# A change to a kernel

A Trainium2 kernel in raw Bass. Each change is traced through the code before it is run; then its result is given, and at the end why.

## The inputs

From the reference program:

~~~python
kernel_name = 'mk_seq_postln_d2_jaxref_r8_29ec37'
~~~

The reference program's inputs, by name, type and shape:

~~~text
L0_attn_resid_pre: float32 [8, 256, 128]
L0_attn_W_Q: float32 [16, 128, 64]
L0_attn_b_Q: float32 [16, 64]
L0_attn_W_K: float32 [16, 128, 64]
L0_attn_b_K: float32 [16, 64]
L0_attn_W_V: float32 [16, 128, 64]
L0_attn_b_V: float32 [16, 64]
L0_attn_W_O: float32 [16, 64, 128]
L0_attn_b_O: float32 [128]
L0_attn_ln1_w: float32 [128]
L0_attn_ln1_b: float32 [128]
L0_attn_ln2_w: float32 [128]
L0_attn_ln2_b: float32 [128]
L0_ffn_Wr: float32 [128, 16]
L0_ffn_br: float32 [16]
L0_ffn_W1: float32 [16, 128, 256]
L0_ffn_b1: float32 [16, 256]
L0_ffn_W2: float32 [16, 256, 128]
L0_ffn_b2: float32 [16, 128]
L1_attn_W1: float32 [1, 128]
L1_attn_b1: float32 [128]
L1_attn_W2: float32 [256, 128]
L1_ffn_wqkv: float32 [2, 128, 1536]
L1_ffn_q_scale: float32 [2, 64]
L1_ffn_k_scale: float32 [2, 64]
L1_ffn_wo: float32 [2, 512, 128]
L1_ffn_ln_g: float32 [2, 128]
L1_ffn_ln_b: float32 [2, 128]
L1_ffn_w1: float32 [2, 128, 682]
L1_ffn_b1: float32 [2, 682]
L1_ffn_w2: float32 [2, 341, 128]
L1_ffn_b2: float32 [2, 128]
~~~

## The kernel

This version passes the check below. Parts that the changes do not touch are left out, as marked.

~~~python
import concourse.bass as bass
from concourse import mybir
from contextlib import ExitStack
F32 = mybir.dt.float32
BF16 = mybir.dt.bfloat16
I32 = mybir.dt.int32
ALU = mybir.AluOpType
ACT = mybir.ActivationFunctionType
AX = mybir.AxisListType
P = 128
D = 128
B, S = 8, 256
TB = S // P
NT = B * TB
CH = 4
NC = NT // CH
EPS = 1e-5
H0, DH = 16, 64
PAIRS0 = H0 // 2
SLOTS = B * PAIRS0
# ... lines 21 to 26 stand in the diff
HID = 341
FCH = [(0, 128), (128, 128), (256, HID - 256)]
SCRATCH = 11264
NEG = -1e30
R_BQ, R_BK, R_BV, R_BO, R_LN1W, R_LN1B, R_CB1 = 0, 8, 16, 24, 25, 26, 27
R_B1, R_LV = 28, 60
LV = 8
FREE = 1
def build_program(nc, A, out):
    with ExitStack() as ctx:
        def sb(name, shape, dt=F32):
            return ctx.enter_context(nc.sbuf_tensor(name, shape, dt))
        def sem(name):
            return ctx.enter_context(nc.semaphore(name))
        psum = ctx.enter_context(nc.psum_tensor("psum", [P, 8, 512], F32))
        def bank(k):
            return psum[:, k, :]
        ident = sb("ident", [P, P])
        identb = sb("identb", [P, P], BF16)
        causal = sb("causal", [P, P])
        band0 = sb("band0", [P, 2, P], BF16)
        band1 = sb("band1", [P, 2, 192], BF16)
        shift = sb("shift", [P, P])
# ... lines 50 to 55 stand in the diff
        bo_all = sb("bo_all", [P, D])
        w_qkv0 = sb("w_qkv0", [P, PAIRS0, WCOLS])
        w_o0 = sb("w_o0", [P, PAIRS0, D])
        ln2w = sb("ln2w", [P, D])
        ln2b = sb("ln2b", [P, D])
        w_r = sb("w_r", [P, NE])
        br = sb("br", [P, NE])
        b2e = sb("b2e", [NE, D])
        w1c = sb("w1c", [P, D])
        w2c = sb("w2c", [P, 2, D])
        wqkv1 = sb("wqkv1", [P, 3 * INNER])
        wo1 = sb("wo1", [P, PAIRS1, D])
        wf1 = sb("wf1", [P, 2 * HID])
        wf2 = sb("wf2", [P, 3, D])
# ... lines 70 to 74 left out
        stream = sb("stream", [P, 3 * NT, D])
        x3 = stream[:, 0:NT, :]
        acc = stream[:, NT:2 * NT, :]
        x0 = stream[:, 2 * NT:3 * NT, :]
# ... lines 79 to 96 left out
        def from_big(*dims):
            return carve(0, dims)
        def from_scratch(*dims):
            return carve(1, dims)
        xT = sb("xT", [P, NT * P])
        comb = sb("comb", [P, NT, NE])
# ... lines 103 to 106 left out
        x_in = sem("x_in")
        w_in = sem("w_in")
        rows_zero = sem("rows_zero")
        rows_in = [sem(f"rows_in{i}") for i in range(2)]
        qkv_in, wo_in, bias_in = sem("qkv_in"), sem("wo_in"), sem("bias_in")
        const_ready = sem("const_ready")
        vec_ps = sem("vec_ps")
        vec_ready = sem("vec_ready")
        bo_ps = sem("bo_ps")
        phase_done = sem("phase_done")
# ... lines 117 to 123 left out
        a_var, a_rstd, a_xn, a_tr, a_xt = (sem(f"a_{n}") for n in ("var", "rstd", "xn", "tr", "xt"))
        xn = x3
        bv_wide = acc[:, 0:PAIRS0, :]
        bv_ready = sem("bv_ready")
        bo_ready = sem("bo_ready")
# ... lines 129 to 132 left out
        vS = [from_scratch(TB, P) for i in range(2)]
        pr = [from_scratch(TB, 2, S) for i in range(2)]
        pt = [from_scratch(TB * S) for i in range(2)]
        mx = from_scratch(4)
# ... lines 137 to 142 stand in the diff
                                    "pt0", "pt1", "z", "zsb"))
        def score_bank(s, t):
            return bank(2 * s + t)
        def slot_live(g):
            return not isinstance(g, int) or 0 <= g < SLOTS
        def later(count):
            return not isinstance(count, int) or count > 0
        def run_slots(eng, slot):
            full = (2, SLOTS - 4)
            for g in range(-3, full[0]):
                slot(g, g % 2, g // 2)
            with eng.Fori(0, (full[1] - full[0]) // 2) as i:
                for s in range(2):
                    slot(i * 2 + (full[0] + s), s, i + full[0] // 2)
            for g in range(full[1], SLOTS):
                slot(g, g % 2, g // 2)
        at[1] = 0
        mid = [from_scratch(CH, D) for i in range(2)]
        uC = [from_scratch(CH, D) for i in range(2)]
        lg = from_scratch(NT, NE)
        ex = from_scratch(NT, NE)
        rmax = from_scratch(NT)
        rsum = from_scratch(NT)
        m8 = from_scratch(NT, 8)
        top2 = from_scratch(NT, 8)
# ... lines 168 to 183 stand in the diff
        x2 = [from_big(TB, D) for _ in range(4)]
        sqj = two(from_big, TB, D)
        ssq = two(from_big, TB)
        mq = two(from_big, TB)
        rn = two(from_big, TB)
        nrm = two(from_big, TB, D)
        xnT = [from_big(2 * S) for _ in range(4)]
        rel = two(from_big, TB * S)
        zb = two(from_big, S)
        az = two(from_big, S)
        sp = two(from_big, S)
        (e_var, e_rstd, e_x2, e_ssq, e_mq, e_rn, e_nrm, e_xnps, e_xn, e_sim, e_rel, e_ctr, e_zb, e_log, e_sp,
         e_o, e_y, e_yvar, e_yrstd, e_x3) = (sem(f"e_{n}") for n in (
# ... lines 197 to 231 left out
        (f_xc, f_xT, f_hT, f_qk, f_sq, f_rot, f_add, f_ss, f_rk, f_kn, f_rq, f_rq8, f_vps, f_v, f_tr, f_trs,
         f_s, f_nb, f_e, f_p, f_t, f_pt0, f_pt1, f_z, f_zsb, f_wo, f_xm, f_sh, f_var, f_rstd, f_hn,
         f_h2ps, f_h2, f_g, f_a, f_gl, f_hg, f_w2, f_x, f_zero, f_wqk, f_wv, f_wwo, f_wf1, f_wf2) = (
             sem(f"f_{n}") for n in (
# ... lines 236 to 238 left out
        layer_in = sem("layer_in")
        h_var, h_rstd, h_out = sem("h_var"), sem("h_rstd"), sem("h_out")
# ... lines 241 to 262 left out
        def run_steps(eng, step, after=None):
# ... lines 264 to 276 left out
        out_sem = sem("out_sem")
# ... lines 278 to 280 left out
        def _(sp_):
            sp_.dma_start(x0[:], A["L0_attn_resid_pre"].rearrange("b (t p) d -> p (b t) d", p=P)).then_inc(x_in, 16)
# ... lines 283 to 285 left out
            for r, name in ((R_BQ, "Q"), (R_BK, "K"), (R_BV, "V")):
                sp_.dma_start(vrows[0][r:r + PAIRS0, :], A[f"L0_attn_b_{name}"].rearrange("(a two) k -> a (two k)", two=2)
                              ).then_inc(rows_in[0], 16)
            for j, name in enumerate("QKV"):
                for h in range(2):
                    o = j * P + h * DH
                    sp_.dma_start(w_qkv0[:, :, o:o + DH],
                                  A[f"L0_attn_W_{name}"].rearrange("(a two) d k -> two d a k", two=2)[h]).then_inc(qkv_in, 16)
            sp_.dma_start(w_o0[:], A["L0_attn_W_O"].rearrange("h k d -> (h k) d").rearrange("(a p) d -> p a d", p=P)
                          ).then_inc(wo_in, 16)
            sp_.dma_start(bo_all[:], A["L0_attn_b_O"].partition_broadcast(P)).then_inc(bias_in, 16)
# ... lines 297 to 322 stand in the diff
            sp_.wait_ge(layer_in, 32)
            n_in = [32]
            def second(dst, src_):
                sp_.dma_start(dst, src_).then_inc(layer_in, 16)
                n_in[0] += 16
            for ready in (f_wqk, f_wv, f_wwo, f_wf1, f_wf2):
                sp_.sem_inc(ready, B)
# ... lines 330 to 333 left out
            sp_.sem_inc(f_wqk, B)
# ... lines 335 to 337 left out
            sp_.sem_inc(f_wv, B)
# ... lines 339 to 341 left out
            sp_.sem_inc(f_wwo, B)
# ... lines 343 to 346 left out
            sp_.sem_inc(f_wf1, B)
# ... lines 348 to 350 left out
            sp_.sem_inc(f_wf2, B)
# ... lines 352 to 357 left out
        def _(pool):
# ... lines 359 to 367 left out
            pool.affine_select(out=ident[:], in_=ident[:], compare_op=ALU.not_equal, fill=1.0, base=0,
                               pattern=[[-1, P]], channel_multiplier=1)
            pool.affine_select(out=causal[:], in_=causal[:], compare_op=ALU.is_ge, fill=0.0, base=0,
                               pattern=[[-1, P]], channel_multiplier=1)
            pool.affine_select(out=band0[:], in_=band0[:], compare_op=ALU.is_ge, fill=NEG, base=0,
                               pattern=[[0, 2], [-1, P]], channel_multiplier=1)
            pool.affine_select(out=band1[:], in_=band1[:], compare_op=ALU.is_ge, fill=NEG, base=WIN,
                               pattern=[[0, 2], [-1, 192]], channel_multiplier=1)
            pool.affine_select(out=shift[:], in_=shift[:], compare_op=ALU.not_equal, fill=1.0, base=1,
                               pattern=[[-1, P]], channel_multiplier=1)
            pool.affine_select(out=carry[:], in_=carry[:], compare_op=ALU.not_equal, fill=1.0,
                               base=-(P - 1), pattern=[[-1, P]], channel_multiplier=1)
            pool.drain()
            pool.affine_select(out=band0[:], in_=band0[:], compare_op=ALU.is_ge, fill=NEG, base=WIN,
                               pattern=[[0, 2], [1, P]], channel_multiplier=-1)
# ... lines 383 to 388 stand in the diff
                pool.tensor_tensor(rstd[:, c, :], ve[:, c, :], mhalf[:, 0:CH], ALU.pow).then_inc(a_rstd, 1)
            end_phase(pool, 1)
            for s in range(2):
                pool.memset(kZ[s][64:P, 0, :], 0.0)
                pool.memset(kZ[s][0:64, 1, :], 0.0)
            pool.drain().then_inc(b_zero, 1)
            def rows(r, n, src, w=P):
                pool.dma_start(vrows[1][r:r + n, 0:w], src).then_inc(rows_in[1], 16)
            rows(R_B1, NE * KE, A["L0_ffn_b1"].rearrange("e (k p) -> (e k) p", p=P))
            for la in range(LAYERS):
                rows(R_LV + LV * la, 1, A["L1_ffn_ln_g"][la:la + 1, :])
                rows(R_LV + LV * la + 1, 1, A["L1_ffn_ln_b"][la:la + 1, :])
                for half in range(2):
                    for c, (o, w) in enumerate(FCH):
                        rows(R_LV + LV * la + 2 + 3 * half + c, 1,
                             A["L1_ffn_b1"][la:la + 1, half * HID + o:half * HID + o + w], w)
            def load(dst, src):
                pool.dma_start(dst, src).then_inc(w_in, 16)
            load(ln2w[:], A["L0_attn_ln2_w"].partition_broadcast(P))
            load(w_r[:], A["L0_ffn_Wr"])
            load(br[:], A["L0_ffn_br"].partition_broadcast(P))
# ... lines 410 to 413 left out
            for j, name in enumerate(("q", "k")):
                load(qks[:, j], A[f"L1_ffn_{name}_scale"].rearrange("a b -> (a b)").partition_broadcast(P)
# ... lines 416 to 419 left out
            pool.tensor_tensor(x3, x0, bo_all[:].unsqueeze(1).to_broadcast([P, NT, D]), ALU.add)
            pool.drain()
            pool.tensor_tensor(x0, x0, ln2b[:].unsqueeze(1).to_broadcast([P, NT, D]), ALU.add)
            pool.drain().then_inc(c_x0, 1)
            end_phase(pool, 2)
            pool.memset(top2[:], -1.0)
# ... lines 426 to 429 left out
            for q in range(NC + 1):
                if q < NC:
                    pool.wait_ge(c_mid, q + 1)
                    pool.tensor_tensor(uC[q % 2], mid[q % 2], x0[:, q * CH:(q + 1) * CH, :], ALU.add).then_inc(c_u, 1)
                    pool.wait_ge(c_var, c_count(q, 0))
                    ln_rstd(q, 0)
# ... lines 436 to 445 stand in the diff
                pool.tensor_tensor(rstd[:, b % 2, 0:TB], ve[:, b % 2, 0:TB], mhalf[:, 0:TB], ALU.pow).then_inc(e_rstd, 1)
            def inverse_norm0(b):
                pool.wait_ge(e_mq, b + 1)
                pool.tensor_tensor(rn[b % 2][:], mq[b % 2][:], mhalf[:, 0:TB], ALU.pow).then_inc(e_rn, 1)
# ... lines 450 to 471 left out
            def copy_x(m):
# ... lines 473 to 476 left out
                pool.tensor_copy(xc[:], stream[:, bass.ds(m * TB, TB), :]).then_inc(f_xc, 1)
            def add_rot(m, s, i):
# ... lines 479 to 482 left out
                pool.tensor_tensor(qk[s][t][:, j * INNER:(j + 1) * INNER], t1[i % 2], t2[i % 2],
                                   ALU.add).then_inc(f_add, 1)
# ... lines 485 to 490 left out
            def scale_keys(m, s):
                pool.drain()
                for t in range(TB):
                    kk = qk[s][t][:, INNER:].rearrange("p (h k) -> p h k", h=H1)
                    last = pool.tensor_tensor(kk, kk, rqk[:, t, H1:].unsqueeze(2).to_broadcast([P, H1, DH]), ALU.mult)
                last.then_inc(f_kn, 1)
# ... lines 497 to 518 left out
        def _(act):
# ... lines 520 to 524 left out
            act.activation(bv_wide, vec[:, R_BV:R_BV + PAIRS0].unsqueeze(2).to_broadcast([P, PAIRS0, P]),
                           ACT.Copy).then_inc(bv_ready, 1)
# ... lines 527 to 531 left out
            act.wait_ge(b_zero, 2)
            def qk_out(g, s):
# ... lines 534 to 537 left out
                act.activation(kZ[s][0:64, 0, :], bank(6)[0:64, S:2 * S], ACT.Identity,
                               bias=wst[s][0:64, 3 * P + 1:3 * P + 2])
                act.activation(kZ[s][64:P, 1, :], bank(6)[64:P, S:2 * S], ACT.Identity,
                               bias=wst[s][64:P, 3 * P + 1:3 * P + 2]).then_inc(b_qksb, 1)
            def expo(g, s, t):
# ... lines 543 to 545 left out
                for h in range(2):
                    last = act.activation(pr[s][:, t, h, :], score_bank(s, t)[:, h * S:(h + 1) * S], ACT.Exp,
                                          bias=nb[s][:, 2 * t + h:2 * t + h + 1], scale=DH ** -0.5,
                                          accum_out=sm[s][:, 2 * t + h:2 * t + h + 1])
                last.then_inc(b_e, 1)
            def probs_out(g):
# ... lines 552 to 554 left out
                act.activation(pt[0][:], bank(4), ACT.Copy).then_inc(b_pt0, 1)
            def z_out(g):
                act.wait_ge(b_z, g + 1)
                apart(act)
                act.activation(zT[:, g, :], bank(4)[:, 0:S], ACT.Copy).then_inc(b_zsb, 1)
# ... lines 560 to 562 left out
                if slot_live(g + 1): expo(g + 1, 1 - s, 1)
                if slot_live(g): z_out(g)
                if slot_live(g + 3): qk_out(g + 3, 1 - s)
            run_slots(act, slot)
# ... lines 567 to 600 stand in the diff
                act.wait_ge(e_x2, b + 1)
                for t in range(TB):
                    last = act.activation(sqj[b % 2][:, t, :], x2[b % 4][:, t, :], ACT.Square,
                                          accum_out=ssq[b % 2][:, t:t + 1])
                last.then_inc(e_ssq, 1)
            def turned_out0(b):
# ... lines 607 to 609 left out
                act.activation(xnT[b % 4][:], bank(b % 2), ACT.Copy).then_inc(e_xn, 1)
# ... lines 611 to 613 left out
            def counter_out(b):
# ... lines 615 to 618 left out
                act.activation(z, bank(4 + b % 2)[:, 0:S], ACT.Identity, bias=vec[:, R_CB1:R_CB1 + 1])
# ... lines 620 to 624 left out
                act.activation(a, a, ACT.Ln, bias=onecol[:]).then_inc(e_log, 1)
# ... lines 626 to 633 left out
            def shift_in(m, s):
# ... lines 635 to 638 left out
                act.activation(hT[s][64:P, 1:S], bank(5)[64:P, 0:S - 1], ACT.Copy).then_inc(f_hT, 1)
# ... lines 640 to 644 left out
            def value_out(m, s, t):
# ... lines 646 to 648 left out
                act.activation(v1[s][:, t, :], bank(4 + t), ACT.Copy).then_inc(f_v, 1)
            def turned_out(m, s, u):
# ... lines 651 to 655 left out
                if u % 2:
                    act.activation(q1T[s][:, a:a + 2, :], src, ACT.Copy).then_inc(f_trs, 1)
                else:
                    act.activation(k1Z[s][0:64, a:a + 2, 0, :], src[0:64], ACT.Copy)
                    act.activation(k1Z[s][64:P, a:a + 2, 1, :], src[64:P], ACT.Copy).then_inc(f_trs, 1)
            def expo(m, s, a):
# ... lines 662 to 665 left out
                for t in range(TB):
                    for h in range(2):
# ... lines 668 to 671 left out
                        last = act.activation(o, src, ACT.Exp, bias=nb1[k][:, t, h:h + 1],
                                              scale=rq8[s][:, t, 2 * a + h:2 * a + h + 1],
                                              accum_out=sm1[k][:, t, h:h + 1])
                last.then_inc(f_e, 1)
            def probs_out(m, a):
                act.wait_ge(f_t, m * 4 + a + 1)
                act.activation(pt1[0][:], bank(2)[:, 0:3 * P], ACT.Copy).then_inc(f_pt0, 1)
            def z_out(m, s, a):
# ... lines 680 to 682 left out
                act.activation(oT1[s][:, a, :], bank(2)[:, 0:S], ACT.Copy).then_inc(f_zsb, 1)
            def normed_out(m):
                act.wait_ge(f_wf1, m + 1)
                act.wait_ge(f_h2ps, m + 1)
                act.activation(h2T[:], bank(6)[:, 0:S], ACT.Identity,
                               scale=lv[:, 0:1], bias=lv[:, 1:2]).then_inc(f_h2, 1)
            def gelus(m):
# ... lines 690 to 692 left out
                for c, (o, w) in enumerate(FCH):
                    last = act.activation(gl[0:w, c, :], hidden_bank(1, c), ACT.Gelu, bias=lv[0:w, 5 + c:6 + c])
                last.then_inc(f_gl, 1)
# ... lines 696 to 723 left out
        def _(pe):
            pe.wait_ge(const_ready, 1)
            pe.wait_ge(rows_in[0], 16 * N_ROWS[0])
            pe.transpose(bank(7)[:, 0:P], vrows[0][:], ident[:]).then_inc(vec_ps, 1)
# ... lines 728 to 739 left out
            pe.wait_ge(b_zero, 2)
            def project(g, s, turn):
                pe.wait_ge(staged[s], (turn + 1) * 32)
# ... lines 743 to 788 left out
            def attn_out0(c):
                if c >= 2:
                    pe.wait_ge(c_mid, c - 1)
                else:
                    pe.wait_ge((b_qksb, b_vsb)[c], SLOTS)
# ... lines 794 to 799 left out
                mm.then_inc(c_o, 1)
# ... lines 801 to 804 left out
            def turn_x1(c):
# ... lines 806 to 810 left out
                mm.then_inc(c_xtps, 1)
            pe.wait_ge(rows_in[1], 16 * N_ROWS[1])
            pe.transpose(bank(0)[:, 0:P], vrows[1][:], ident[:]).then_inc(vec_ps, 1)
# ... lines 814 to 816 left out
            def logits(c):
                pe.wait_ge(c_xt, c + 1)
                for t in range(c * CH, (c + 1) * CH):
                    mm = pe.matmul(bank(2)[:, t * NE:(t + 1) * NE], xT[:, t * P:(t + 1) * P], w_r[:],
# ... lines 821 to 827 left out
            def turn_comb(c):
                pe.wait_ge(c_comb, 1)
                if c:
                    pe.wait_ge(c_ct, c)
                for t in range(CH):
                    mm = pe.transpose(bank(6)[0:NE, t * P:(t + 1) * P], comb[:, c * CH + t, :], ident[:])
                mm.then_inc(c_ctps, 1)
            def bias_out(c):
                pe.wait_ge(c_ct, c + 1)
                if c:
                    pe.wait_ge(c_acc, c)
                for t in range(CH):
# ... lines 840 to 878 stand in the diff
                if b >= 2:
                    pe.wait_ge(e_xn, b - 1)
                for t in range(TB):
                    pe.transpose(bank(b % 2)[:, t * P:(t + 1) * P], x2[b % 4][:, t, :], ident[:])
                    mm = pe.transpose(bank(b % 2)[:, S + t * P:S + (t + 1) * P], nrm[b % 2][:, t, :], ident[:])
# ... lines 884 to 1074 left out
        def _(dve):
            def ln_stats(src, n, k, ready):
# ... lines 1077 to 1082 left out
                dve.tensor_scalar(ve[:, k, 0:n], mv[:, k, 0:n, 1], EPS, None, ALU.add).then_inc(ready, 1)
            def ln_apply(dst, src, n, k):
                for t in range(n):
                    last = dve.tensor_scalar(dst(t), src(t), mv[:, k, t, 0:1], rstd[:, k, t:t + 1],
                                             ALU.subtract, ALU.mult)
                return last
# ... lines 1089 to 1091 left out
            for c in range(NC + 1):
                if c < NC:
                    ln_stats(lambda t: x0[:, c * CH + t, :], CH, c, a_var)
                if c:
                    dve.wait_ge(a_rstd, c)
# ... lines 1097 to 1102 stand in the diff
            dve.wait_ge(bias_in, 32)
            dve.wait_ge(bo_ps, 1)
            dve.tensor_tensor(bo_all[:], bo_all[:], bank(5)[:, 0:D], ALU.add).then_inc(bo_ready, 1)
            mask = causal[:].unsqueeze(1).to_broadcast([P, 2, P])
            def neg_max(g, s):
                dve.wait_ge(b_s, g + 1)
                s0, s1 = (score_bank(s, t).rearrange("p (h n) -> p h n", h=2) for t in range(TB))
                dve.tensor_tensor(s0[:, :, 0:P], s0[:, :, 0:P], mask, ALU.mult)
                dve.tensor_tensor(s1[:, :, P:S], s1[:, :, P:S], mask, ALU.mult)
                dve.drain()
                dve.tensor_reduce(mx[:, 0:2], s0[:, :, 0:P], AX.X, ALU.max)
                dve.tensor_reduce(mx[:, 2:4], s1, AX.X, ALU.max)
                dve.drain()
                dve.tensor_scalar(nb[s][:, 0:2], mx[:, 0:2], -DH ** -0.5, 0.0, ALU.mult, ALU.min)
                dve.tensor_scalar(nb[s][:, 2:4], mx[:, 2:4], -DH ** -0.5, None, ALU.mult).then_inc(b_nb, 1)
            def normalise(g, s):
# ... lines 1119 to 1121 left out
                for t in range(TB):
                    for h in range(2):
                        last = dve.tensor_scalar(pr[s][:, t, h, :], pr[s][:, t, h, :], rs[:, 2 * t + h:2 * t + h + 1],
                                                 None, ALU.mult)
                last.then_inc(b_p, 1)
# ... lines 1127 to 1152 left out
            def mid_stats(c):
                dve.wait_ge(c_o, c + 1)
# ... lines 1155 to 1181 left out
            bc = lambda v: v.unsqueeze(2).to_broadcast([P, NT, NE])
            dve.wait_ge(c_top, 1)
            dve.wait_ge(c_lg, NC)
            dve.tensor_tensor(lg[:], bank(2)[:, 0:NT * NE].rearrange("p (t e) -> p t e", t=NT),
                              br[:].unsqueeze(1).to_broadcast([P, NT, NE]), ALU.add)
            dve.drain()
            dve.tensor_reduce(rmax[:], lg[:], AX.X, ALU.max)
            dve.drain()
            dve.tensor_tensor(lg[:], lg[:], bc(rmax[:]), ALU.subtract).then_inc(c_sub, 1)
            dve.wait_ge(c_exp, 1)
            dve.tensor_reduce(rsum[:], ex[:], AX.X, ALU.add)
            dve.drain()
            dve.reciprocal(rsum[:], rsum[:])
            dve.drain()
            dve.tensor_tensor(ex[:], ex[:], bc(rsum[:]), ALU.mult)
            dve.drain()
            for t in range(NT):
                dve.max(m8[:, t, :], ex[:, t, :])
            dve.drain()
            dve.tensor_copy(top2[:, :, 0:2], m8[:, :, 0:2])
            dve.tensor_tensor(rsum[:], m8[:, :, 0], m8[:, :, 1], ALU.add)
# ... lines 1203 to 1234 stand in the diff
            def normed(b):
                dve.wait_ge(e_rstd, b + 1)
                ln_apply(lambda t: x2[b % 4][:, t, :], lambda t: acc[:, b * TB + t, :], TB, b % 2).then_inc(e_x2, 1)
            def square_floor(b):
                dve.wait_ge(e_ssq, b + 1)
                dve.tensor_scalar(mq[b % 2][:], ssq[b % 2][:], 1e-12, None, ALU.max).then_inc(e_mq, 1)
            def unit_rows(b):
# ... lines 1242 to 1244 left out
                for t in range(TB):
                    last = dve.tensor_scalar(nrm[b % 2][:, t, :], x2[b % 4][:, t, :], rn[b % 2][:, t:t + 1], None, ALU.mult)
                last.then_inc(e_nrm, 1)
            def softplus(b):
# ... lines 1249 to 1251 left out
                dve.scalar_tensor_tensor(sp[b % 2][:], zb[b % 2][:], 0.0, az[b % 2][:], ALU.max, ALU.add).then_inc(e_sp, 1)
# ... lines 1253 to 1272 left out
            dve.sem_inc(f_x, B)
            def rotate(m, i):
# ... lines 1275 to 1288 left out
                dve.tensor_tensor(o2[:, :, 32:64], src[:, :, 0:32], cb[:, :, 32:64], ALU.mult).then_inc(f_rot, 1)
# ... lines 1290 to 1293 left out
            def query_scales(m, s):
                dve.wait_ge(f_rq, m + 1)
                dve.tensor_scalar(rq8[s][:], rqk[:, :, 0:H1], 8.0, None, ALU.mult)
                dve.tensor_scalar(nrq8[s][:], rqk[:, :, 0:H1], -8.0, None, ALU.mult).then_inc(f_rq8, 1)
            def neg_max(m, s, a):
# ... lines 1299 to 1303 left out
                dve.tensor_tensor(nb1[k][:], mx1[k][:], nrq8[s][:, :, 2 * a:2 * a + 2], ALU.mult).then_inc(f_nb, 1)
            def normalise1(m, a):
# ... lines 1306 to 1309 left out
                for h in range(2):
                    dve.tensor_scalar(p0[k][:, h, :], p0[k][:, h, :], rs1[k][:, 0, h:h + 1], None, ALU.mult)
                    last = dve.tensor_scalar(p1[k][:, h, WIN:S], p1[k][:, h, WIN:S], rs1[k][:, 1, h:h + 1], None, ALU.mult)
                last.then_inc(f_p, 1)
# ... lines 1314 to 1316 left out
            def residual_mid(m, s):
                dve.wait_ge(f_wo, m + 1)
                dve.tensor_tensor(xm[s][:], stream[:, bass.ds(m * TB, TB), :],
                                  bank(6)[:, 0:S].rearrange("p (t d) -> p t d", t=TB), ALU.add).then_inc(f_xm, 1)
            def residual_out(m, s):
                dve.wait_ge(f_w2, m + 1)
                dve.tensor_tensor(stream[:, bass.ds(m * TB + NT, TB), :], xm[s][:],
                                  bank(7)[:, 0:S].rearrange("p (t d) -> p t d", t=TB), ALU.add).then_inc(f_x, 1)
# ... lines 1325 to 1331 left out
            def gate(m):
# ... lines 1333 to 1335 left out
                for c, (o, w) in enumerate(FCH):
                    last = dve.scalar_tensor_tensor(hg[0:w, c, :], hidden_bank(0, c), lv[0:w, 2 + c:3 + c],
                                                    gl[0:w, c, :], ALU.add, ALU.mult)
                last.then_inc(f_hg, 1)
# ... lines 1340 to 1380 left out
def rotary_tables():
# ... lines 1382 to 1386 left out
    base = ((half + np.float32(0.4 * DH)) / np.float32(1.4 * DH)).astype(np.float32)
# ... lines 1388 to 1394 left out
def kernel(**inputs):
# ... lines 1396 to 1399 left out
    arrays, A = {}, {}
    for name in _INS + ["tables"]:
        a = rotary_tables() if name == "tables" else np.ascontiguousarray(inputs[name])
        arrays[f"in_{name}"] = a
        A[name] = nc.dram_tensor(f"in_{name}", a.shape, mybir.dt.from_np(a.dtype), kind="ExternalInput").ap()
# ... lines 1405 to 1408 left out
~~~

## The check

Each version is built for the chip and then run in the instruction-level simulator with its race detector on. The run must end, and the outputs must be finite and agree with the reference within bounds. A version can fail by a data race, a semaphore race, a deadlock, NaN or inf, wrong values, a read of memory that it has not written, or a refusal by the build. The simulator fills memory that was never written with NaN and refuses most reads of bytes that still belong to an earlier tile. The race detector takes semaphore waits and drains, with what follows from them, as order. Queue order serves between TensorE's matmuls and transposes, except in the row-tile case below; on another engine it does not order a compute instruction's write after an earlier compute instruction's read, whatever the distance. It also counts as data races, when nothing orders them, two engines on one PSUM bank and 32-partition quadrant, reads included; two matmuls from different row tiles of one tiling mode into one bank and quadrant; and two Pool instructions in which different Q7 cores both read or both write the same 16 partitions, the cores being counted from each operand's start partition. A wait on an engine's compute instruction covers its earlier compute instructions. Most reads of SBUF or PSUM bytes last written under another tensor's name are refused, padding included.

## Change 1, to the kernel above

~~~diff
--- before.py
+++ after.py
@@ -21,6 +21,9 @@
 WCOLS = 3 * P + 2
 NE, HE = 16, 256
 KE = HE // P
+EROWS = NT * P
+TILES = 2 * NT + NE - 1
+WROW = HE + KE
 LAYERS, H1, WIN = 2, 8, 64
 INNER = H1 * DH
 PAIRS1 = H1 // 2
@@ -50,6 +53,11 @@
         carry = sb("carry", [P, P])
         mhalf = sb("mhalf", [P, TB * H1])
         onecol = sb("onecol", [P, 1])
+        lower = sb("lower", [P, P])
+        ones = sb("ones", [P, P])
+        ebase = sb("ebase", [P, NE])
+        within = sb("within", [P, NE, NT])
+        steps = sb("steps", [P, TILES])
         zrow = sb("zrow", [P, 1])
         vrows = [sb(f"vrows{i}", [P, P]) for i in range(2)]
         vec = sb("vec", [P, P])
@@ -137,6 +145,10 @@
         nb = [from_scratch(4) for i in range(2)]
         sm = [from_scratch(4) for i in range(2)]
         rs = from_scratch(4)
+        zfill = sb("zfill", [P, NE * EROWS * D // (SLOTS * P)])
+        d_fill = sem("d_fill")
+        xd = nc.dram_tensor("routed_in", (NE * EROWS, D), F32, kind="Internal").ap()
+        xd_fill = xd.rearrange("(g p r) d -> p g (r d)", g=SLOTS, p=P)
         staged = [sem(f"b_staged{i}") for i in range(2)]
         (b_zero, b_qk, b_qksb, b_v, b_vsb, b_s, b_nb, b_e, b_p, b_t0, b_t1, b_pt0, b_pt1, b_z, b_zsb) = (
             sem(f"b_{n}") for n in ("zero", "qk", "qksb", "v", "vsb", "s", "nb", "e", "p", "t0", "t1",
@@ -168,16 +180,47 @@
         rest = from_scratch(NT, NE)
         combT = [from_scratch(CH * P)[0:NE] for i in range(2)]
         (c_x0, c_top, c_o, c_mid, c_u, c_var, c_rstd, c_x1, c_xtps, c_xt, c_lg, c_sub, c_exp, c_comb,
-         c_two, c_ctps, c_ct, c_yb, c_acc) = (sem(f"c_{n}") for n in (
+         c_ctps, c_ct, c_yb, c_acc) = (sem(f"c_{n}") for n in (
              "x0", "top", "o", "mid", "u", "var", "rstd", "x1", "xtps", "xt", "lg", "sub", "exp",
-             "comb", "two", "ctps", "ct", "yb", "acc"))
+             "comb", "ctps", "ct", "yb", "acc"))
         at[0] = 0
-        w1e = [sb(f"w1e{i}", [P, HE]) for i in range(2)]
-        w2e = [sb(f"w2e{i}", [P, KE, D]) for i in range(2)]
-        gE = [from_scratch(KE, CH * P) for i in range(2)]
-        b1x = [from_scratch(KE) for i in range(2)]
-        we_in = [sem(f"we_in{i}") for i in range(2)]
-        u_ready, g_ready, y_ready, acc_done = (sem(n) for n in ("u_ready", "g_ready", "y_ready", "acc_done"))
+        w1all = from_big(NE, WROW)
+        w2all = from_big(NE, KE, D)
+        got = [[from_big(D) for t in range(NT)] for k in range(2)]
+        sel = from_scratch(NT, NE)
+        hi = from_scratch(NT, NE)
+        incl = from_scratch(NE, NT)
+        pos = from_scratch(NT, NE)
+        slotf = from_scratch(2, NT)
+        wgt = from_scratch(2, NT)
+        ncnt = from_scratch(NE)
+        nlive = from_scratch(NE, NT)
+        nt_e = from_scratch(NE)
+        cum = from_scratch(NE)
+        past = from_scratch(TILES, NE)
+        tile_e = from_scratch(TILES)
+        tile_c = from_scratch(TILES)
+        tile_j = from_scratch(TILES)
+        sloti = sb("sloti", [P, 2, NT], I32)
+        backi = sb("backi", [P, 2, NT], I32)
+        back = from_scratch(NT, NE)
+        backf = from_scratch(2, NT)
+        shiftc = from_scratch(NE)
+        tile_ei = sb("tile_ei", [1, TILES], I32)
+        tile_row = sb("tile_row", [1, TILES], I32)
+        xtile = [from_scratch(D) for i in range(4)]
+        xtT = [from_scratch(P) for i in range(2)]
+        w1s = [from_scratch(WROW) for i in range(2)]
+        gE = [from_scratch(KE, P) for i in range(2)]
+        otile = [from_scratch(D) for i in range(4)]
+        base = x0
+        od = nc.dram_tensor("routed_out", (TILES * P, D), F32, kind="Internal").ap()
+        x_tile = [sem(f"x_tile{i}") for i in range(4)]
+        o_tile = [sem(f"o_tile{i}") for i in range(4)]
+        (d_w, d_b1, d_sel, d_rank, d_pos, d_sent, d_map, d_tr, d_xT, d_up, d_g, d_down, d_out, d_back) = (
+            sem(f"d_{n}") for n in ("w", "b1", "sel", "rank", "pos", "sent", "map", "tr", "xT", "up", "g",
+                                    "down", "out", "back"))
+        got_in = [sem(f"got{c}") for c in range(NC)]
         at[0] = 0
         def two(make, *dims):
             return [make(*dims) for _ in range(2)]
@@ -297,26 +340,40 @@
             sp_.dma_start(ln2b[:], A["L0_attn_ln2_b"].partition_broadcast(P)).then_inc(bias_in, 16)
             sp_.wait_ge(phase_done, 4)
             sp_.wait_ge(qkv_in, 6 * 16)
+            sp_.wait_ge(b_zero, 2)
             def stage(b, a, g, s):
                 if later(g - 1):
                     sp_.wait_ge(b_v, g - 1)
                     sp_.wait_ge(b_qksb, g - 1)
                 sp_.dma_start(wst[s][:], w_qkv0[:, a, :]).then_inc(staged[s], 16)
                 sp_.dma_start(xst[s][:], xT[:, bass.ds(b * S, S)]).then_inc(staged[s], 16)
+                sp_.dma_start(xd_fill[:, bass.ds(g, 1), :].rearrange("p a n -> p (a n)"), zfill[:]).then_inc(d_fill, 16)
             for a in range(PAIRS0):
                 stage(0, a, a, a % 2)
             with sp_.Fori(1, B) as b:
                 with sp_.Fori(0, PAIRS0 // 2) as pp:
                     for s in range(2):
                         stage(b, pp * 2 + s, b * PAIRS0 + pp * 2 + s, s)
-            for e in range(2):
-                sp_.dma_start(w1e[e][:], A["L0_ffn_W1"][e]).then_inc(we_in[e], 16)
-                sp_.dma_start(w2e[e][:], A["L0_ffn_W2"][e].rearrange("(k p) d -> p k d", p=P)).then_inc(we_in[e], 16)
-            with sp_.Fori(1, NE // 2) as i:
-                for e in range(2):
-                    sp_.wait_ge(y_ready, i * (2 * NC) + ((e - 1) * NC + 2))
-                    sp_.dma_start(w1e[e][:], A["L0_ffn_W1"][i * 2 + e]).then_inc(we_in[e], 16)
-                    sp_.dma_start(w2e[e][:], A["L0_ffn_W2"][i * 2 + e].rearrange("(k p) d -> p k d", p=P)).then_inc(we_in[e], 16)
+            sp_.wait_ge(c_o, NC)
+            sp_.dma_start(w1all[:, :, 0:HE], A["L0_ffn_W1"].rearrange("e d h -> d e h")).then_inc(d_w, 16)
+            for k in range(KE):
+                sp_.dma_start(w2all[:, :, k, :], A["L0_ffn_W2"].rearrange("e (k p) d -> k p e d", p=P)[k]
+                              ).then_inc(d_w, 16)
+            sp_.wait_ge(d_map, 1)
+            sp_.wait_ge(d_sent, 2 * NT * 16)
+            def fetch(j):
+                if j >= 4:
+                    sp_.wait_ge(d_tr, j - 3)
+                row = sp_.value_load(tile_row[0:1, j:j + 1], min_val=0, max_val=NE * EROWS - P)
+                sp_.dma_start(xtile[j % 4], xd[bass.ds(row, P), :]).then_inc(x_tile[j % 4], 16)
+            def put(j):
+                sp_.wait_ge(d_out, j + 1)
+                sp_.dma_start(od[j * P:(j + 1) * P, :], otile[j % 4]).then_inc(o_tile[j % 4], 16)
+            for j in range(TILES + 4):
+                if j < TILES:
+                    fetch(j)
+                if j >= 4:
+                    put(j - 4)
             sp_.wait_ge(phase_done, 16)
             sp_.dma_start(lv[:], vec[:, R_LV:R_LV + LV]).then_inc(layer_in, 16)
             sp_.dma_start(rotc[:], rot[:, 0]).then_inc(layer_in, 16)
@@ -383,6 +440,15 @@
             pool.affine_select(out=band1[:], in_=band1[:], compare_op=ALU.is_ge, fill=NEG, base=0,
                                pattern=[[0, 2], [1, 192]], channel_multiplier=-1)
             pool.tensor_copy(identb[:], ident[:])
+            pool.memset(lower[:], 1.0)
+            pool.memset(ones[:], 1.0)
+            pool.memset(within[:], 1.0)
+            pool.iota(ebase[:], [[EROWS, NE]], base=0, channel_multiplier=0, allow_small_or_imprecise_dtypes=True)
+            pool.iota(steps[:], [[1, TILES]], base=0, channel_multiplier=0, allow_small_or_imprecise_dtypes=True)
+            pool.drain()
+            pool.memset(within[:, :, 0], 0.0)
+            pool.affine_select(out=lower[:], in_=lower[:], compare_op=ALU.is_ge, fill=0.0, base=-1,
+                               pattern=[[1, P]], channel_multiplier=-1)
             pool.drain().then_inc(const_ready, 1)
             for c in range(NC):
                 pool.wait_ge(a_var, c + 1)
@@ -436,10 +502,20 @@
                 if q >= 1:
                     pool.wait_ge(c_var, c_count(q - 1, 1))
                     ln_rstd(q - 1, 1)
-            for c in range(NC):
-                y = acc[:, c * CH:(c + 1) * CH, :]
-                pool.wait_ge(c_xtps, c + 1)
-                pool.tensor_tensor(y, y, y, ALU.add).then_inc(c_two, 1)
+            pool.wait_ge(d_pos, 1)
+            pool.wait_ge(d_fill, SLOTS * 16)
+            for t in range(NT):
+                for k in range(2):
+                    pool.indirect_dma_start(out=xd, out_offset=bass.IndirectOffsetOnAxis(ap=sloti[:, k, t:t + 1], axis=0),
+                                            in_=acc[:, t, :], in_offset=None).then_inc(d_sent, 16)
+            pool.wait_ge(d_back, 1)
+            for i in range(4):
+                pool.wait_ge(o_tile[i], 16 * len(range(i, TILES, 4)))
+            for t in range(NT):
+                for k in range(2):
+                    pool.indirect_dma_start(out=got[k][t], out_offset=None, in_=od,
+                                            in_offset=bass.IndirectOffsetOnAxis(ap=backi[:, k, t:t + 1], axis=0)
+                                            ).then_inc(got_in[t // CH], 16)
             end_phase(pool, 3)
             def norm_rstd(b):
                 pool.wait_ge(e_var, b + 1)
@@ -567,34 +643,40 @@
             end_phase(act, 2)
             act.wait_ge(vec_ps, 2)
             act.activation(vec[:, R_B1:P], bank(0)[:, R_B1:P], ACT.Copy).then_inc(vec_ready, 1)
-            act.sem_inc(g_ready, 2)
+            act.drain()
+            act.wait_ge(c_o, NC)
+            act.activation(w1all[:, :, HE:WROW], vec[:, R_B1:R_B1 + NE * KE].rearrange("p (e k) -> p e k", k=KE),
+                           ACT.Copy).then_inc(d_b1, 1)
             for c in range(NC):
                 act.wait_ge(c_xtps, c + 1)
                 act.activation(xT[:, c * CH * P:(c + 1) * CH * P], bank(4 + c % 2), ACT.Copy).then_inc(c_xt, 1)
             act.wait_ge(c_sub, 1)
             act.activation(ex[:], lg[:], ACT.Exp).then_inc(c_exp, 1)
-            def gelu(n, u, e):
-                if u % NC == 0:
-                    act.activation(b1x[u // NC], vec[:, bass.ds(e * KE + R_B1, KE)], ACT.Copy)
-                    act.drain()
-                act.wait_ge(u_ready, n + 1)
-                act.wait_ge(y_ready, n + 1)
-                for kt in range(KE):
-                    last = act.activation(gE[u % 2][:, kt, :], bank(2 * (u % 2) + kt), ACT.Gelu,
-                                          bias=b1x[u // NC][:, kt:kt + 1])
-                last.then_inc(g_ready, 1)
             def comb_out(c):
                 act.wait_ge(c_ctps, c + 1)
                 if c >= 2:
                     act.wait_ge(c_yb, c - 1)
                 act.activation(combT[c % 2], bank(6)[0:NE, :], ACT.Copy).then_inc(c_ct, 1)
-            with act.Fori(0, NE // 2 - 1) as i:
-                for u in range(2 * NC):
-                    gelu(i * 2 * NC + u, u, i * 2 + u // NC)
-            for u in range(2 * NC):
-                gelu((NE // 2 - 1) * 2 * NC + u, u, NE - 2 + u // NC)
-                if u < NC:
-                    comb_out(u)
+            for c in range(NC):
+                comb_out(c)
+            def gelu(j):
+                act.wait_ge(d_up, j + 1)
+                if j >= 2:
+                    act.wait_ge(d_down, j - 1)
+                for kt in range(KE):
+                    last = act.activation(gE[j % 2][:, kt, :], bank(2 + j % 2)[:, kt * P:(kt + 1) * P], ACT.Gelu,
+                                          bias=w1s[j % 2][:, HE + kt:HE + kt + 1])
+                last.then_inc(d_g, 1)
+            def out_tile(j):
+                act.wait_ge(d_down, j + 1)
+                if j >= 4:
+                    act.wait_ge(o_tile[j % 4], 16 * (j // 4))
+                act.activation(otile[j % 4], bank(4 + j % 2)[:, 0:D], ACT.Copy).then_inc(d_out, 1)
+            for j in range(TILES + 1):
+                if j < TILES:
+                    gelu(j)
+                if j >= 1:
+                    out_tile(j - 1)
             end_phase(act, 3)
             act.preload_act_table_set("natural_log_exp_and_others")
             def squares(b):
@@ -840,39 +922,49 @@
                     mm = pe.matmul(bank(7)[:, t * P:(t + 1) * P], combT[c % 2][:, t * P:(t + 1) * P],
                                    b2e[:], start=True, stop=True)
                 mm.then_inc(c_yb, 1)
-            pe.sem_inc(y_ready, 2)
-            def up(n, u, turn):
-                if u % NC == 0:
-                    pe.wait_ge(we_in[u // NC % 2], (turn + 1) * 32)
-                pe.wait_ge(g_ready, n + 1)
+            pe.wait_ge(d_sel, 1)
+            flat = sel.rearrange("p t e -> p (t e)")
+            pe.matmul(bank(0)[:, 0:NT * NE], lower[:], flat, start=True, stop=True)
+            pe.matmul(bank(1)[:, 0:NT * NE].rearrange("p (e t) -> p e t", t=NT), ones[:],
+                      sel.rearrange("p t e -> p e t"), start=True, stop=True).then_inc(d_rank, 1)
+            for c in range(NC + 1):
+                if c < NC:
+                    turn_comb(c)
+                if c >= 1:
+                    bias_out(c - 1)
+            def turn_tile(j):
+                pe.wait_ge(x_tile[j % 4], 16 * (j // 4 + 1))
+                if j >= 2:
+                    pe.wait_ge(d_xT, j - 1)
+                pe.transpose(bank(j % 2)[:, 0:P], xtile[j % 4], ident[:]).then_inc(d_tr, 1)
+            def up(j):
+                pe.wait_ge(d_xT, j + 1)
+                if j >= 2:
+                    pe.wait_ge(d_g, j - 1)
                 for kt in range(KE):
-                    mm = pe.matmul(bank(2 * (u % 2) + kt), w1e[u // NC % 2][:, kt * P:(kt + 1) * P],
-                                   xT[:, (u % NC) * CH * P:(u % NC + 1) * CH * P], start=True, stop=True)
-                mm.then_inc(u_ready, 1)
-            def down(n, u):
-                pe.wait_ge(g_ready, n + 1 + 2)
-                pe.wait_ge(acc_done, n + 1)
-                for t in range(CH):
-                    for kt in range(KE):
-                        mm = pe.matmul(bank(4 + u % 2)[:, t * P:(t + 1) * P], gE[u % 2][:, kt, t * P:(t + 1) * P],
-                                       w2e[u // NC][:, kt, :], start=(kt == 0), stop=(kt == KE - 1))
-                mm.then_inc(y_ready, 1)
-            pe.wait_ge(vec_ready, 1)
-            up(0, 0, 0)
-            pe.wait_ge(c_comb, 1)
-            with pe.Fori(0, NE // 2 - 1) as i:
-                for u in range(2 * NC):
-                    up(i * 2 * NC + u + 1, u + 1, i + (u + 1) // (2 * NC))
-                    down(i * 2 * NC + u, u)
-            for u in range(2 * NC):
-                n = (NE // 2 - 1) * 2 * NC + u
-                if u + 1 < 2 * NC:
-                    up(n + 1, u + 1, NE // 2 - 1)
-                down(n, u)
-                if u < NC:
-                    turn_comb(u)
-                if 1 <= u <= NC:
-                    bias_out(u - 1)
+                    mm = pe.matmul(bank(2 + j % 2)[:, kt * P:(kt + 1) * P], w1s[j % 2][:, kt * P:(kt + 1) * P],
+                                   xtT[j % 2], start=True, stop=True)
+                mm.then_inc(d_up, 1)
+            def down(j):
+                e = pe.value_load(tile_ei[0:1, j:j + 1], min_val=0, max_val=NE - 1)
+                pe.wait_ge(d_g, j + 1)
+                if j >= 2:
+                    pe.wait_ge(d_out, j - 1)
+                for kt in range(KE):
+                    mm = pe.matmul(bank(4 + j % 2)[:, 0:D], gE[j % 2][:, kt, :], w2all[:, bass.ds(e, 1), kt, :],
+                                   start=(kt == 0), stop=(kt == KE - 1))
+                mm.then_inc(d_down, 1)
+            pe.wait_ge(d_map, 1)
+            pe.wait_ge(d_w, 3 * 16)
+            turn_tile(0)
+            turn_tile(1)
+            up(0)
+            for j in range(TILES):
+                if j + 2 < TILES:
+                    turn_tile(j + 2)
+                if j + 1 < TILES:
+                    up(j + 1)
+                down(j)
             end_phase(pe, 3)
             def turn0(b):
                 pe.wait_ge(e_nrm, b + 1)
@@ -1097,6 +1189,7 @@
                     ln_apply(lambda t: xn[:, (c - 1) * CH + t, :], lambda t: x0[:, (c - 1) * CH + t, :], CH,
                              c - 1).then_inc(a_xn, 1)
             end_phase(dve, 1)
+            dve.memset(zfill[:], 0.0)
             for s in range(2):
                 dve.memset(score_bank(s, 0).rearrange("p (h n) -> p h n", h=2)[:, :, P:S], 0.0)
             dve.drain().then_inc(b_zero, 1)
@@ -1203,32 +1296,114 @@
             dve.drain()
             dve.tensor_scalar(rsum[:], rsum[:], 1e-9, None, ALU.max)
             for t in range(NT):
-                dve.match_replace(rest[:, t, :], top2[:, t, :], ex[:, t, :], 0.0)
+                dve.match_replace(rest[:, t, :], top2[:, t, :], ex[:, t, :], -1.0)
             dve.drain()
             dve.reciprocal(rsum[:], rsum[:])
-            dve.tensor_tensor(rest[:], ex[:], rest[:], ALU.subtract)
-            dve.drain()
-            dve.tensor_tensor(comb[:], rest[:], bc(rsum[:]), ALU.mult).then_inc(c_comb, 1)
-            dve.sem_inc(acc_done, 2)
-            dve.wait_ge(c_two, NC)
-            def add_expert(n, u, e):
-                dve.wait_ge(y_ready, n + 1 + 2)
-                for t in range(CH):
-                    tt = (u % NC) * CH + t
-                    dve.scalar_tensor_tensor(acc[:, tt, :], bank(4 + u % 2)[:, t * P:(t + 1) * P],
-                                             comb[:, tt, e], acc[:, tt, :], ALU.mult, ALU.add)
-                dve.drain().then_inc(acc_done, 1)
-            with dve.Fori(0, NE // 2 - 1) as i:
-                for u in range(2 * NC):
-                    add_expert(i * 2 * NC + u, u, bass.ds(i * 2 + u // NC, 1))
-            for u in range(2 * NC):
-                e = NE - 2 + u // NC
-                add_expert((NE // 2 - 1) * 2 * NC + u, u, slice(e, e + 1))
-                if 1 <= u <= NC:
-                    y = acc[:, (u - 1) * CH:u * CH, :].rearrange("p t d -> p (t d)")
-                    dve.wait_ge(c_yb, u)
-                    dve.tensor_tensor(y, y, bank(7), ALU.add).then_inc(c_acc, 1)
-                    dve.drain()
+            dve.tensor_scalar(sel[:], rest[:], 0.0, None, ALU.is_lt)
+            dve.drain().then_inc(d_sel, 1)
+            dve.tensor_tensor(rest[:], ex[:], sel[:], ALU.mult)
+            dve.drain()
+            dve.tensor_tensor(comb[:], rest[:], bc(rsum[:]), ALU.mult)
+            dve.drain().then_inc(c_comb, 1)
+            dve.wait_ge(d_rank, 1)
+            total = bank(1)[:, 0:NT * NE].rearrange("p (e t) -> p e t", t=NT)
+            dve.tensor_tensor_scan(incl.rearrange("p e t -> p (e t)"), within[:].rearrange("p e t -> p (e t)"),
+                                   bank(1)[:, 0:NT * NE], 0.0, ALU.mult, ALU.add)
+            dve.drain()
+            dve.tensor_copy(ncnt, incl[:, :, NT - 1])
+            dve.tensor_tensor(pos, incl.rearrange("p e t -> p t e"), total.rearrange("p e t -> p t e"), ALU.subtract)
+            dve.drain()
+            dve.tensor_tensor(pos, pos, bank(0)[:, 0:NT * NE].rearrange("p (t e) -> p t e", e=NE), ALU.add)
+            dve.drain()
+            dve.tensor_tensor(pos, pos, ebase[:].unsqueeze(1).to_broadcast([P, NT, NE]), ALU.add)
+            dve.drain()
+            dve.tensor_tensor(pos, pos, sel, ALU.mult)
+            dve.drain()
+            dve.tensor_reduce(slotf[:, 0, :], pos, AX.X, ALU.max)
+            dve.tensor_reduce(slotf[:, 1, :], pos, AX.X, ALU.add)
+            dve.drain()
+            dve.tensor_tensor(slotf[:, 1, :], slotf[:, 1, :], slotf[:, 0, :], ALU.subtract)
+            dve.drain()
+            dve.tensor_copy(sloti[:], slotf)
+            dve.drain().then_inc(d_pos, 1)
+            dve.tensor_scalar(nlive, ebase[:].rearrange("p (a t) -> p a t", a=1).to_broadcast([P, NE, NT]),
+                              float(P) / EROWS, None, ALU.mult)
+            dve.drain()
+            dve.tensor_tensor(nlive, ncnt.unsqueeze(2).to_broadcast([P, NE, NT]), nlive, ALU.is_gt)
+            dve.drain()
+            dve.tensor_reduce(nt_e, nlive, AX.X, ALU.add)
+            dve.drain()
+            dve.tensor_tensor_scan(cum, ones[:, 0:NE], nt_e, 0.0, ALU.mult, ALU.add)
+            dve.drain()
+            dve.tensor_scalar(tile_j[0:1, :], cum[0:1, NE - 1:NE].to_broadcast([1, TILES]), -1.0, None, ALU.add)
+            dve.drain()
+            dve.tensor_tensor(tile_j[0:1, :], tile_j[0:1, :], steps[0:1, :], ALU.min)
+            dve.drain()
+            c1 = cum[0:1, :].unsqueeze(1).to_broadcast([1, TILES, NE])
+            dve.tensor_tensor(past[0:1], c1, tile_j[0:1, :].unsqueeze(2).to_broadcast([1, TILES, NE]), ALU.is_le)
+            dve.drain()
+            dve.tensor_reduce(tile_e[0:1, :], past[0:1], AX.X, ALU.add)
+            dve.drain()
+            dve.tensor_tensor(past[0:1], past[0:1], c1, ALU.mult)
+            dve.drain()
+            dve.tensor_reduce(tile_c[0:1, :], past[0:1], AX.X, ALU.max)
+            dve.drain()
+            dve.tensor_tensor(tile_c[0:1, :], tile_j[0:1, :], tile_c[0:1, :], ALU.subtract)
+            dve.drain()
+            dve.scalar_tensor_tensor(tile_c[0:1, :], tile_e[0:1, :], float(NT), tile_c[0:1, :], ALU.mult, ALU.add)
+            dve.drain()
+            dve.tensor_scalar(tile_c[0:1, :], tile_c[0:1, :], float(P), None, ALU.mult)
+            dve.tensor_copy(tile_ei[:], tile_e[0:1, :])
+            dve.drain()
+            dve.tensor_copy(tile_row[:], tile_c[0:1, :])
+            dve.drain().then_inc(d_map, 1)
+            dve.tensor_tensor(shiftc, cum, nt_e, ALU.subtract)
+            dve.drain()
+            dve.scalar_tensor_tensor(shiftc, shiftc, float(P), ebase[:], ALU.mult, ALU.subtract)
+            dve.drain()
+            dve.tensor_tensor(back, pos, shiftc.unsqueeze(1).to_broadcast([P, NT, NE]), ALU.add)
+            dve.drain()
+            dve.tensor_tensor(back, back, sel, ALU.mult)
+            dve.drain()
+            dve.tensor_reduce(backf[:, 0, :], back, AX.X, ALU.max)
+            dve.tensor_reduce(backf[:, 1, :], back, AX.X, ALU.add)
+            dve.drain()
+            dve.tensor_tensor(backf[:, 1, :], backf[:, 1, :], backf[:, 0, :], ALU.subtract)
+            dve.drain()
+            dve.tensor_copy(backi[:], backf)
+            dve.drain().then_inc(d_back, 1)
+            dve.tensor_tensor(hi, pos, slotf[:, 0, :].unsqueeze(2).to_broadcast([P, NT, NE]), ALU.is_equal)
+            dve.drain()
+            dve.tensor_tensor(hi, hi, comb[:], ALU.mult)
+            dve.drain()
+            dve.tensor_reduce(wgt[:, 0, :], hi, AX.X, ALU.add)
+            dve.drain()
+            dve.tensor_tensor(hi, comb[:], hi, ALU.subtract)
+            dve.drain()
+            dve.tensor_reduce(wgt[:, 1, :], hi, AX.X, ALU.add)
+            for c in range(NC):
+                dve.wait_ge(c_yb, c + 1)
+                dve.scalar_tensor_tensor(base[:, c * CH:(c + 1) * CH, :].rearrange("p t d -> p (t d)"),
+                                         acc[:, c * CH:(c + 1) * CH, :].rearrange("p t d -> p (t d)"), 2.0, bank(7),
+                                         ALU.mult, ALU.add).then_inc(c_acc, 1)
+            dve.wait_ge(d_b1, 1)
+            dve.wait_ge(d_w, 3 * 16)
+            def take_tile(j):
+                e = dve.value_load(tile_ei[0:1, j:j + 1], min_val=0, max_val=NE - 1)
+                if j >= 2:
+                    dve.wait_ge(d_g, j - 1)
+                dve.tensor_copy(w1s[j % 2], w1all[:, bass.ds(e, 1), :].rearrange("p a n -> p (a n)"))
+                dve.wait_ge(d_tr, j + 1)
+                if j >= 2:
+                    dve.wait_ge(d_up, j - 1)
+                dve.tensor_copy(xtT[j % 2], bank(j % 2)[:, 0:P]).then_inc(d_xT, 1)
+            for j in range(TILES):
+                take_tile(j)
+            for t in range(NT):
+                dve.wait_ge(got_in[t // CH], CH * 2 * 16)
+                dve.scalar_tensor_tensor(acc[:, t, :], got[0][t], wgt[:, 0, t:t + 1], base[:, t, :], ALU.mult, ALU.add)
+                dve.drain()
+                dve.scalar_tensor_tensor(acc[:, t, :], got[1][t], wgt[:, 1, t:t + 1], acc[:, t, :], ALU.mult, ALU.add)
             end_phase(dve, 3)
             def norm_stats(b):
                 ln_stats(lambda t: acc[:, b * TB + t, :], TB, b % 2, e_var)
~~~

### Trace

1. Hunks in order.
- Constants: EROWS=2048, TILES=47, WROW=258.
- New SBUF `lower`, `ones`, `ebase`, `within`, `steps`.
- `zfill` [128, 16·2048·128/(64·128)=512], `d_fill`, DRAM `xd` (32768 rows).
- `c_two` removed; `w1all`, `w2all`, `got` carved from big; routing tables and tile buffers from scratch; `base = x0`; DRAM `od`; semaphores `d_*`, `x_tile`, `o_tile`, `got_in`.
- SP: waits `b_zero`, zero-fills `xd`, loads all expert weights, runs `fetch`/`put`.
- Pool: constants; scatter of `acc` into `xd`, gather from `od`.
- ACT: bias copy into `w1all`, `comb_out` moved early, `gelu`/`out_tile` on banks 2–5.
- PE: rank matmuls into banks 0, 1; `turn_comb`/`bias_out` early; `turn_tile`, `up`, `down`.
- DVE: `zfill` memset; routing arithmetic; `base`; `take_tile`; final combine.

2. Space. Big needs 16·258 + 16·2·128 + 32·128 = 4128+4096+4096 = 12320 floats; `zT` holds 64 slots × 256 = 16384. `carve` and the size of big are left out. Scratch in floats:
- Kept buffers: mid 1024, uC 1024, lg/ex 512, rmax/rsum 32, m8/top2 256, rest 256, combT 1024, total 4128.
- New tables: sel/hi/incl/pos 1024, slotf/wgt 64, ncnt 16, nlive 256, nt_e/cum 32, past 752, tile_* 141, back 256, backf 32, shiftc 16, total 2589.
- Tile buffers: 512+256+516+512+512 = 2308.
The sum is 9025 floats, 36100 bytes, against 11264 floats, 45056 bytes. It fits.

3. Zero fill. Is `zfill` written before SP reads it? DVE runs `memset(zfill)` then `dve.drain().then_inc(b_zero, 1)`. `b_zero` has two increments in all, Pool's and DVE's, and SP waits for 2. g runs 0..63, giving 64·16 = 1024, the total that Pool awaits with `d_fill, SLOTS * 16` before scattering. Every row of `xd` is written first.

4. Overwriting big. SP and ACT wait `c_o, NC`, raised by the last `attn_out0` matmul. The lines of `attn_out0` that read `zT` are left out. The DMA writes `w1all[:, :, 0:256]` and ACT writes columns 256:258, which are disjoint. DVE waits `d_b1, 1` and `d_w, 48`, the full count of three DMAs, before reading.

5. Banks 0 and 1 for the rank matmuls. ACT read bank 0 for `vec` earlier. That read precedes ACT's `Exp` with `c_exp`; DVE waits `c_exp` before raising `d_sel`, and PE waits `d_sel`. DVE reads both banks after `d_rank`, and drains before `d_map`. PE waits `d_map` before `turn_tile(0)` writes bank 0. Each DVE instruction has one PSUM tensor input, the limit that the Trainium skill gives in "PSUM — Partial Sum Buffer". The rearranged `sel` operand keeps partitions in dim 0.

6. Rank values. `lower[p,j]` keeps 1 where j−p−1 ≥ 0, so bank 0 counts earlier partitions in the same tile. `within` is 0 at t=0, so the scan restarts per expert. Then `pos` = e·2048 + exclusive rank, below 32768 and exact in fp32. After multiplying by `sel`, the max gives the larger slot and sum−max the smaller. A slot of 0 (expert 0, rank 0) comes out as the smaller one, correctly. `match_replace` fills −1 and `ex` ≥ 0, so `is_lt 0` marks the two chosen experts.

7. Tile map. `nlive[e,t]` starts as `ebase` broadcast along the last axis: shape [P,1,16] to [P,16,16], value t·2048·128/2048 = 128t. This relies on NE = NT = 16, which holds. `nt_e` = ceil(count/128). The total T ≤ 32+15 = 47.
- Example `nt_e` = (2,0,3), so cum = (2,2,5).
- j=0: tile_e=0, row 0.
- j=2: two entries ≤ 2, tile_e=2, tile_c = 2−2 = 0, row 2·16·128 = 4096 = expert 2's base.
- j ≥ T clamps to T−1, a valid repeat.
The largest row is (15·16+15)·128 = 32640 = `max_val`.

8. Back map. `back` = rank + 128·(cum−nt_e), the `od` row of that token. Does k=0 name the same expert in `backf` and `wgt`? The larger `pos` is the larger expert, whose `od` tiles come later, so its `back` is also larger. For `hi`, an unselected `pos` of 0 never equals the max, which is at least 2048, and `comb` is 0 there anyway. The pairing holds. `base` = 2·acc + bias replaces the removed doubling plus bank 7 add.

9. Tile pipeline counts.
- `fetch(j)` overwrites `xtile[j%4]` after `d_tr ≥ j−3`, meaning turn j−4 finished.
- `turn_tile(j)` waits `d_xT ≥ j−1`, DVE's read of bank j%2 for j−2.
- `take_tile(j)` waits `d_g ≥ j−1`; gelu j−2 followed `d_up`, so both readers of `w1s` are finished.
- `up(j)` waits `d_xT ≥ j+1`, which covers the earlier `w1s` copy on DVE.
- `down(j)` waits `d_out ≥ j−1`; `out_tile(j)` waits `o_tile ≥ 16·(j//4)`.
Each `x_tile` and `o_tile` semaphore has one DMA in flight: fetch j+4 needs turn j, which waited on fetch j. That is the one-semaphore-per-slot rule of the Trainium skill, "DMA: Bandwidth & Descriptors".

10. Deadlock? PE order is turn0, turn1, up0, turn2, up1, down0. turn2 needs take0, which has no blocking waits beyond `d_tr ≥ 1`. up1 needs take1. take2 needs gelu0, which needs up0. SP order is fetch0..4, put0, fetch5. turn4 is issued at j=2, after down1; put0 needs only down0. out_tile(4) needs put0, already issued. At the end, puts 43..46 follow with Pool totals 12,12,12,11 per slot. Earlier, DVE's `c_acc` loop follows `d_back` and needs only `c_yb`; PE's `bias_out` waits on it without DVE needing PE further. No cycle forms.

11. First uses of banks 2–5. `up(0)` writes bank 2, last read by DVE for logits, covered by `d_map`. `up(1)` writes bank 3, whose earlier use is partly left out. `down` writes banks 4, 5, last read by ACT's `xT` copies, which precede `c_exp`. Bank 6: `turn_comb(c)` waits `c_ct, c`; bank 7: `bias_out` waits `c_acc, c`.

12. `acc` and `x0`. Is `acc` final at the scatter? The removed code waited `c_xtps`. Now `d_pos` follows `c_lg ≥ NC`, which follows `c_xt`, which follows `c_xtps`. The final writes to `acc` follow `got_in`, downstream of fetches that waited `d_sent` at its full 512. DVE's own read of `acc` and write of `base` carry `c_acc`. No DVE drain lies between them and the first combine. The chain closes it: `d_xT` increments come later on DVE and cover them, then up, gelu, down, out_tile, put, gather and `got_in`. The same chain covers the last `wgt` reduce. Pool's reads of `x0` for `uC` precede `c_u`; the consumer of `c_u` is left out.

13. Gather. Each `got_in` expects 4·2·16 = 128, its full count. `od` is wholly written, all 47 tiles, before Pool reads. `backi` is covered by `d_back`. Scatter indices are unique within and across DMAs. Within the combine loop, tile t's second operation and tile t+1's first touch different `acc` rows.

14. Register operands. `value_load` reads follow `d_map` on SP and PE and a drain on DVE. The register-indexed `w2all` is the moving operand, while the stationary weights are staged through `w1s` at static addresses. On register limits for 47 unrolled loads, or on the semaphore total (about 23 added, the passing total not countable here), the printed lines show no breach.

15. No certain fault is found. The riskiest new access is the rewrite of `acc` and the read of `base` in the final combine, closed by `dve.wait_ge(got_in[t // CH], CH * 2 * 16)` through the chain of step 12. A build refusal over semaphores or registers is the main remaining possibility, then a race on bank 3. The forecast is a pass.

Verdict before the run: it passes the check (chance of passing: 62 in 100).

### Result

The version passed the check. It also gave the right result on a Trainium2 chip.

## Why change 1 passed

A near version produced NaN or inf:

~~~text
NonfiniteError: routed_in has 9856 nan elements, 60.15625%
~~~

From that version to this one (the hunks that bear on the fault; 6 others are left out):

~~~diff
--- before.py
+++ after.py
@@ -146,4 +146,8 @@
         sm = [from_scratch(4) for i in range(2)]
         rs = from_scratch(4)
+        zfill = sb("zfill", [P, NE * EROWS * D // (SLOTS * P)])
+        d_fill = sem("d_fill")
+        xd = nc.dram_tensor("routed_in", (NE * EROWS, D), F32, kind="Internal").ap()
+        xd_fill = xd.rearrange("(g p r) d -> p g (r d)", g=SLOTS, p=P)
         staged = [sem(f"b_staged{i}") for i in range(2)]
         (b_zero, b_qk, b_qksb, b_v, b_vsb, b_s, b_nb, b_e, b_p, b_t0, b_t1, b_pt0, b_pt1, b_z, b_zsb) = (
@@ -333,4 +341,5 @@
             sp_.wait_ge(phase_done, 4)
             sp_.wait_ge(qkv_in, 6 * 16)
+            sp_.wait_ge(b_zero, 2)
             def stage(b, a, g, s):
                 if later(g - 1):
@@ -339,4 +348,5 @@
                 sp_.dma_start(wst[s][:], w_qkv0[:, a, :]).then_inc(staged[s], 16)
                 sp_.dma_start(xst[s][:], xT[:, bass.ds(b * S, S)]).then_inc(staged[s], 16)
+                sp_.dma_start(xd_fill[:, bass.ds(g, 1), :].rearrange("p a n -> p (a n)"), zfill[:]).then_inc(d_fill, 16)
             for a in range(PAIRS0):
                 stage(0, a, a, a % 2)
@@ -495,8 +504,10 @@
                     ln_rstd(q - 1, 1)
             pool.wait_ge(d_pos, 1)
+            pool.wait_ge(d_fill, SLOTS * 16)
             for t in range(NT):
                 for k in range(2):
                     pool.indirect_dma_start(out=xd, out_offset=bass.IndirectOffsetOnAxis(ap=sloti[:, k, t:t + 1], axis=0),
                                             in_=acc[:, t, :], in_offset=None).then_inc(d_sent, 16)
+            pool.wait_ge(d_back, 1)
             for i in range(4):
                 pool.wait_ge(o_tile[i], 16 * len(range(i, TILES, 4)))
@@ -1179,4 +1190,5 @@
                              c - 1).then_inc(a_xn, 1)
             end_phase(dve, 1)
+            dve.memset(zfill[:], 0.0)
             for s in range(2):
                 dve.memset(score_bank(s, 0).rearrange("p (h n) -> p h n", h=2)[:, :, P:S], 0.0)
~~~

The weakest place is `fetch`, which reads whole tiles: `xd[bass.ds(row, P), :]`, 128 rows × 128 columns = 16384 elements. The scatter through `sloti` writes only 2·16·128 = 4096 of the 32768 rows of `routed_in`, so an expert whose token count is not a multiple of 128 has a part-filled last tile.

The near version had no fill. Its message counts 9856 NaN elements at 60.15625%, and 9856/16384 is exactly that share: 77 of 128 rows of one tile-sized region. This is likely a `fetch` of such a tile; the message names only the tensor. The deciding rule is the simulator's: memory never written holds NaN.

This version writes every row first. `dve.memset(zfill[:], 0.0)` precedes the drain that raises `b_zero`, and SP waits `b_zero, 2`. Each `stage` then stores 128 × 512 zeros into `xd_fill`, and 64 slots give 32768 × 128 elements. `pool.wait_ge(d_fill, SLOTS * 16)` holds the scatter until the full 1024 has arrived, the only count that the Trainium skill, "DMA: Bandwidth & Descriptors", accepts as all data landed. `sp_.wait_ge(d_sent, 2 * NT * 16)` then orders the fetches after the scatter.

The near version on a chip is not run. Its stale rows, if finite, would likely not reach the output there, since only routed rows are gathered back.

The trace in hindsight. Step 3 decided it: it tied `zfill`, `b_zero, 2` and `d_fill, SLOTS * 16` to "Every row of `xd` is written first", though it never said that `fetch` reads part-filled tiles. Step 15 ranked the `acc` rewrite as riskiest; the near version broke at `xd`.

Step 7 is false in "`ebase` broadcast along the last axis": the view [P,1,16] is broadcast along the middle, expert axis, and its values lie along the last; the value 128t and `nt_e` are right. Step 14 holds on the operands: the only stationary weights are those that `up` takes from `w1s`; in `down` the stationary operand is `gE`, which holds activations. Its semaphore estimate "about 23 added" recounts to 27 added and 7 removed, 20 net.

Steps 2, 4, 11 and 12 rested partly on left-out lines. The pass settles space in big, registers, semaphore total and the first write to bank 3.

To carry over. When a change scatters rows by index into an internal DRAM tensor and reads it back in fixed 128-row tiles, count the rows read against the rows written. Check that a fill covers the difference and that the scatter waits for the fill's full semaphore count.
